# A change to a kernel

A Trainium2 kernel in Tile for eight cores. Each change is traced through the code before it is run; then its result is given, and at the end why.

## The inputs

From the reference program:

~~~python
kernel_name = 'mk_conv_seq_d2_conv_nhwc192_b73fcd'
~~~

The reference program's inputs, by name, type and shape, before any split over the cores:

~~~text
x: bfloat16 [16, 56, 56, 192]
L0_conv_ln1_w: bfloat16 [192]
L0_conv_ln1_b: bfloat16 [192]
L0_conv_qkv_w: bfloat16 [192, 576]
L0_conv_qkv_b: bfloat16 [576]
L0_conv_proj_w: bfloat16 [192, 192]
L0_conv_proj_b: bfloat16 [192]
L0_conv_ln2_w: bfloat16 [192]
L0_conv_ln2_b: bfloat16 [192]
L0_conv_mlp_w1: bfloat16 [192, 768]
L0_conv_mlp_b1: bfloat16 [768]
L0_conv_mlp_w2: bfloat16 [768, 192]
L0_conv_mlp_b2: bfloat16 [192]
L1_conv_x_proj_weight: bfloat16 [4, 44, 192]
L1_conv_dt_projs_weight: bfloat16 [4, 192, 12]
L1_conv_dt_projs_bias: bfloat16 [4, 192]
L1_conv_A_logs: bfloat16 [768, 16]
L1_conv_Ds: bfloat16 [768]
L1_conv_ln_weight: bfloat16 [192]
L1_conv_ln_bias: bfloat16 [192]
~~~

## The kernel

This version passes the check below.

~~~python
import math
from contextlib import ExitStack
import concourse.bass as bass
from concourse import mybir
from concourse.masks import make_identity
F32 = mybir.dt.float32
I32 = mybir.dt.int32
I16 = mybir.dt.int16
BF = mybir.dt.bfloat16
AF = mybir.ActivationFunctionType
OP = mybir.AluOpType
AX = mybir.AxisListType
ET = mybir.EngineType
C = 192
L = 3136
CH = 784
NS = 16
G = 2
LO, HI = slice(0, 64), slice(64, 128)
ALL = slice(0, 128)
def input_shard_spec():
    return {"x": (("core_a", "core_b", "hbm"), None, None, None)}
def kernel(tc, ins, outs):
    Kern(tc, tc.nc, ins, outs[0]).build()
class Kern:
    def __init__(self, tc, nc, ins, out):
        self.tc, self.nc, self.ins, self.out = tc, nc, ins, out
        self.upfront = True
        self.rot = 0
        self.rows_done = 0
    def mm(self, out, lhsT, rhs, start=True, stop=True, **kw):
        self.nc.tensor.matmul(out, lhsT=lhsT, rhs=rhs, start=start, stop=stop, **kw)
    def bank(self, dt=F32):
        return self.psm.tile([128, 512 if dt == F32 else 1024], dt, tag="m", name="pm")
    def acopy(self, out, in_, scale=1.0, bias=None):
        if bias is None:
            self.nc.scalar.activation(out, in_, AF.Copy, scale=scale)
        else:
            self.nc.scalar.activation(out, in_, AF.Identity, scale=scale, bias=bias)
    def ecopy(self, out, in_, bias=None):
        if not self.upfront:
            self.acopy(out, in_, bias=bias)
        elif bias is None:
            self.nc.vector.tensor_copy(out, in_)
        else:
            self.nc.vector.tensor_scalar(out, in_, bias, None, OP.add)
    def build(self):
        tc, nc = self.tc, self.nc
        with ExitStack() as es:
            ec = es.enter_context
            self.cst = ec(tc.tile_pool(name="cst", bufs=1))
            self.dram = ec(tc.tile_pool(name="dram", bufs=1, space=bass.MemoryType.DRAM))
            ec(tc.manual_schedule(engines={ET.PE, ET.Activation, ET.DVE, ET.Pool}))
            self.sp = ec(tc.tile_pool(name="prep", bufs=1))
            self.idf = self.cst.tile([128, 128], F32, name="idf")
            make_identity(nc, self.idf[:])
            psum = tc.tile_pool(name="psum", bufs=8, space=bass.MemoryType.PSUM)
            self.psm = psum.__enter__()
            self.open_l0(4)
            self.setup_first()
            self.plan()
            g0 = self.preps[0]
            rows = [(img, wi) for img in range(2) for wi in (7, 0, 1, 2, 3, 4, 5, 6)]
            gens, self.rest = [self.l0(*r) for r in rows[:-4]], rows[-4:]
            self.interleave(gens, 4, [self.setup_layer0(), self.setup_scan(), self.wait_for_rows(g0)], apart=6)
            for _ in g0:
                pass
            self.ready = 1
            self.close_l0()
            psum.__exit__(None, None, None)
            self.upfront = False
            self.psm = ec(tc.tile_pool(name="psm", bufs=2, space=bass.MemoryType.PSUM))
            self.psb = ec(tc.tile_pool(name="psb", bufs=1, space=bass.MemoryType.PSUM))
            self.ss = ec(tc.tile_pool(name="scan", bufs=1, reuse_waits="tile"))
            for i in range(2):
                self.yN.append(self.ss.tile([128, L], BF, name="yN0") if i == 0 else self.xT[0])
                self.yX.append(self.ss.tile([128, L], BF, name="yX0") if i == 0 else self.xU[0])
            self.yU.append(self.ss.tile([128, L], BF, name="yU0"))
            self.scan_phase(ec)
    def interleave(self, gens, width, extra=(), apart=0):
        gens, extra = list(gens), list(extra)
        live, since = [], apart
        while gens or live or extra:
            if extra and next(extra[0], "end") == "end":
                extra.pop(0)
            since += 1
            while gens and len(live) < width and since >= apart:
                live.append(gens.pop(0))
                since = 0
            live = [g for g in live if next(g, "end") != "end"]
    def wait_for_rows(self, gen):
        while self.rows_done < 3:
            yield
        yield from gen
    def setup_first(self):
        nc, ins, cst = self.nc, self.ins, self.cst
        self.loads = {}
        for wi in (7, 0, 1, 2, 3)[:4]:
            self.load(0, wi)
        w = self.w = lambda n: ins[n][:]
        names = ["ln1w", "ln1b", "ln2w", "ln2b", "projb", "b2"]
        full = ["L0_conv_ln1_w", "L0_conv_ln1_b", "L0_conv_ln2_w", "L0_conv_ln2_b", "L0_conv_proj_b", "L0_conv_mlp_b2"]
        vr = self.lp.tile([18, 192], BF, name="vr")
        for i, n in enumerate(full):
            nc.scalar.dma_start(out=vr[i:i + 1, :], in_=w(n).unsqueeze(0))
        nc.scalar.dma_start(out=vr[6:9, :], in_=w("L0_conv_qkv_b").rearrange("(a c) -> a c", a=3))
        nc.scalar.dma_start(out=vr[9:13, :], in_=w("L1_conv_Ds").rearrange("(a c) -> a c", a=4))
        nc.scalar.dma_start(out=vr[13:17, :], in_=w("L1_conv_dt_projs_bias"))
        nc.scalar.dma_start(out=vr[17:18, :], in_=w("L1_conv_ln_weight").unsqueeze(0))
        names += ["qb", "kb", "vb"] + ["D%d" % k for k in range(4)] + ["dtb%d" % k for k in range(4)] + ["lnw"]
        self.vr = vr
        b1r = self.lp.tile([6, 128], BF, name="b1r")
        nc.scalar.dma_start(out=b1r[:], in_=w("L0_conv_mlp_b1").rearrange("(a c) -> a c", a=6))
        self.b1r = b1r
        vb = cst.tile([128, 2, 18], BF, name="vb")
        vf = cst.tile([128, 2, 18], F32, name="vf")
        b1f = cst.tile([128, 6], F32, name="b1f")
        self.vbt, self.vft, self.b1f = vb, vf, b1f
        col = lambda n: (0 if n[-1] == "L" else 1, names.index(n[:-1]))
        self.vb = lambda n, sl=ALL: vb[sl, col(n)[0], col(n)[1]:col(n)[1] + 1]
        self.vf = lambda n, sl=ALL: vf[sl, col(n)[0], col(n)[1]:col(n)[1] + 1]
        q = w("L0_conv_qkv_w")
        self.qkvl = cst.tile([128, 576], BF, name="qkvl")
        self.qkvu = cst.tile([128, 576], BF, name="qkvu")
        nc.vector.memset(self.qkvu[HI, :], 0.0)
        for t, r, e in ((self.qkvl, slice(0, 128), nc.sync), (self.qkvu[LO, :], slice(128, 192), nc.scalar)):
            e.dma_start(out=t[:, 0:192], in_=q[r, 0:192])
            e.dma_start(out=t[:, 192:256], in_=q[r, 320:384])
            e.dma_start(out=t[:, 256:384], in_=q[r, 192:320])
            e.dma_start(out=t[:, 384:576], in_=q[r, 384:576])
        p = w("L0_conv_proj_w")
        self.prl = cst.tile([128, 256], BF, name="prl")
        self.pru = cst.tile([128, 256], BF, name="pru")
        nc.vector.memset(self.pru[HI, :], 0.0)
        for t, r in ((self.prl, slice(0, 128)), (self.pru[LO, :], slice(128, 192))):
            nc.sync.dma_start(out=t[:, 0:192], in_=p[r, :])
            nc.sync.dma_start(out=t[:, 192:256], in_=p[r, 128:192])
        w1 = w("L0_conv_mlp_w1")
        self.w1l = cst.tile([128, 768], BF, name="w1l")
        self.w1u = cst.tile([128, 768], BF, name="w1u")
        nc.vector.memset(self.w1u[HI, :], 0.0)
        nc.sync.dma_start(out=self.w1l[:], in_=w1[0:128, :])
        nc.scalar.dma_start(out=self.w1u[LO, :], in_=w1[128:192, :])
        w2 = w("L0_conv_mlp_w2").rearrange("(a p) c -> p a c", p=128)
        self.w2 = cst.tile([128, 6, 256], BF, name="w2")
        nc.sync.dma_start(out=self.w2[:, :, 0:192], in_=w2)
        nc.scalar.dma_start(out=self.w2[:, :, 192:256], in_=w2[:, :, 128:192])
        self.xw = self.lp.tile([44, 4, 192], BF, name="xw")
        nc.sync.dma_start(out=self.xw[:], in_=w("L1_conv_x_proj_weight").rearrange("k c d -> c k d"))
        self.dwl = self.lp.tile([128, 4, 12], BF, name="dwl")
        self.dwu = self.lp.tile([64, 4, 12], BF, name="dwu")
        dw = w("L1_conv_dt_projs_weight")
        nc.sync.dma_start(out=self.dwl[:], in_=dw[:, 0:128, :].rearrange("k d r -> d k r"))
        nc.sync.dma_start(out=self.dwu[:], in_=dw[:, 128:192, :].rearrange("k d r -> d k r"))
        self.alg = self.lp.tile([128, 6, 16], BF, name="alg")
        al = w("L1_conv_A_logs").rearrange("(k d) n -> d k n", k=4)
        nc.sync.dma_start(out=self.alg[:, 0:4], in_=al[0:128])
        for j in range(2):
            for e, sl in enumerate((LO, HI)):
                nc.sync.dma_start(out=self.alg[sl, 4 + j], in_=al[128:192, 2 * j + e])
        self.lnbrow = cst.tile([128, 192], BF, name="lnbrow")
        nc.gpsimd.memset(self.lnbrow[:], 0.0)
        nc.sync.dma_start(out=self.lnbrow[0:1, :], in_=w("L1_conv_ln_bias").unsqueeze(0))
        idf = self.idf
        ident = self.ident = cst.tile([128, 128], BF, name="ident")
        nc.vector.tensor_copy(ident[:], idf[:])
        self.mhalf = cst.tile([98, 4], F32, name="mhalf")
        nc.vector.memset(self.mhalf[:], -0.5)
        self.id56 = cst.tile([128, 56], BF, name="id56")
        nc.vector.tensor_copy(self.id56[LO, :], ident[LO, 0:56])
        nc.vector.tensor_copy(self.id56[HI, :], ident[HI, 64:120])
        self.ones = cst.tile([128, 128], BF, name="ones")
        nc.vector.memset(self.ones[:], 1.0)
        cl = self.cl = cst.tile([128, 256], BF, name="cl")
        cu = cst.tile([128, 256], BF, name="cu")
        nc.vector.memset(cl[:], -1.0)
        nc.vector.memset(cu[:], -1.0)
        nc.vector.tensor_scalar(cl[:, 0:128], idf[:], 192.0, -1.0, OP.mult, OP.add)
        for c0 in (128, 192):
            nc.vector.tensor_scalar(cu[LO, c0:c0 + 64], idf[LO, 0:64], 192.0, -1.0, OP.mult, OP.add)
            nc.vector.tensor_scalar(cu[HI, c0:c0 + 64], idf[HI, 64:128], 192.0, -1.0, OP.mult, OP.add)
        self.cun = cst.tile([128, 256], BF, name="cun")
        self.cux = cst.tile([128, 256], BF, name="cux")
        for t, sl, z in ((self.cun, LO, HI), (self.cux, HI, LO)):
            nc.vector.tensor_copy(t[sl, :], cu[sl, :])
            nc.vector.memset(t[z, :], 0.0)
        self.onesu = cst.tile([128, 1], BF, name="onesu")
        nc.vector.memset(self.onesu[LO, :], 1.0)
        nc.vector.memset(self.onesu[HI, :], 0.0)
        self.row1 = cst.tile([128, 98], BF, name="row1")
        nc.vector.memset(self.row1[:], 0.0)
        nc.vector.memset(self.row1[0:1, :], 1.0)
        self.bias = cst.tile([128, 12], F32, name="bias")
        self.xT = [cst.tile([128, L], BF, name="xT%d" % i) for i in range(2)]
        self.xU = [cst.tile([128, L], BF, name="xU%d" % i) for i in range(2)]
        self.yN, self.yX, self.yU = [], [], []
        self.u = [self.sp.tile([128, 7, 2, 64], BF, name="u%d" % i) for i in range(3)]
        self.upar = 0
        self.dc = [self.sp.tile([128, 7, 2, 64], BF, name="dc%d" % i) for i in range(2)]
        self.uT = [self.sp.tile([128, 7, 2, 128], BF, name="uT%d" % i) for i in range(4)]
        self.utpar = 0
        self.uTbusy = [False] * 4
        self.A = cst.tile([128, 6, 16], F32, name="A")
        self.dtb = cst.tile([128, 6], F32, name="dtb")
        self.wdcl = cst.tile([128, 4, 128], BF, name="wdcl")
        self.wdcu = cst.tile([128, 4, 128], BF, name="wdcu")
        self.wdt = cst.tile([128, 4, 256], BF, name="wdt")
        self.diagD = cst.tile([128, 2, 128], BF, name="diagD")
        self.diagW = cst.tile([128, 2, 128], BF, name="diagW")
        self.carry = [cst.tile([128, NS], F32, name="carry%d" % t) for t in range(3)]
    def setup_layer0(self):
        nc = self.nc
        ident, qkvl, qkvu, bias = self.ident, self.qkvl, self.qkvu, self.bias
        p = self.bank(BF)
        nc.tensor.transpose(p[:, 0:18], self.vr[:, 0:128], ident[0:18, 0:18])
        nc.tensor.transpose(p[LO, 18:36], self.vr[:, 128:192], ident[0:18, 0:18])
        nc.tensor.transpose(p[HI, 18:36], self.vr[:, 128:192], ident[0:18, 0:18])
        nc.tensor.transpose(p[:, 36:42], self.b1r[:, :], ident[0:6, 0:6])
        nc.vector.tensor_copy(self.vbt[:].rearrange("p a b -> p (a b)"), p[:, 0:36])
        nc.vector.tensor_copy(self.vft[:].rearrange("p a b -> p (a b)"), p[:, 0:36])
        nc.vector.tensor_copy(self.b1f[:], p[:, 36:42])
        yield
        scale = (C // 6) ** -0.5
        pt = self.bank()
        j = [0]
        def fold(wl, wu, c0, m, vl, vu):
            o = pt[0:m, j[0]:j[0] + 1]
            j[0] += 1
            self.mm(o, wl[:, c0:c0 + m], vl, True, False)
            self.mm(o, wu[:, c0:c0 + m], vu, False, True)
            return o
        bl, bu = self.vb("ln1bL"), self.vb("ln1bU")
        bbf = self.cst.tile([128, 2], BF, name="bbf")
        nc.vector.memset(bbf[HI, 1:2], 0.0)
        o = [fold(qkvl, qkvu, c0, m, bl, bu) for c0, m in ((0, 128), (128, 128), (256, 128), (384, 128), (512, 64))]
        nc.vector.tensor_scalar(bias[:, 0:1], o[0], self.vf("qbL"), scale, OP.add, OP.mult)
        nc.vector.tensor_scalar(bias[LO, 1:2], o[1][LO], self.vf("qbU", LO), scale, OP.add, OP.mult)
        nc.vector.tensor_scalar(bias[HI, 1:2], o[1][HI], self.vf("kbU", HI), None, OP.add)
        nc.vector.tensor_scalar(bias[:, 2:3], o[2], self.vf("kbL"), None, OP.add)
        nc.vector.tensor_scalar(bbf[:, 0:1], o[3], self.vf("vbL"), None, OP.add)
        nc.vector.tensor_scalar(bbf[LO, 1:2], o[4], self.vf("vbU", LO), None, OP.add)
        for d, n, sl in ((qkvl, "ln1wL", ALL), (qkvu, "ln1wU", ALL)):
            nc.vector.tensor_scalar(d[:, 0:192], d[:, 0:192], self.vf(n, sl), scale, OP.mult, OP.mult)
            nc.vector.tensor_scalar(d[:, 192:576], d[:, 192:576], self.vf(n, sl), None, OP.mult)
        yield
        o = [fold(self.prl, self.pru, c0, 128, bbf[:, 0:1], bbf[:, 1:2]) for c0 in (0, 128)]
        nc.vector.tensor_scalar(bias[:, 4:5], o[0], self.vf("projbL"), None, OP.add)
        nc.vector.tensor_scalar(bias[:, 5:6], o[1], self.vf("projbU"), None, OP.add)
        bl, bu = self.vb("ln2bL"), self.vb("ln2bU")
        j0 = j[0]
        for i in range(6):
            fold(self.w1l, self.w1u, i * 128, 128, bl, bu)
        nc.vector.tensor_tensor(bias[:, 6:12], pt[:, j0:j0 + 6], self.b1f[:], OP.add)
        nc.vector.tensor_scalar(self.w1l[:], self.w1l[:], self.vf("ln2wL"), None, OP.mult)
        nc.vector.tensor_scalar(self.w1u[:], self.w1u[:], self.vf("ln2wU"), None, OP.mult)
        yield
    def setup_scan(self):
        nc, ident, idf = self.nc, self.ident, self.idf
        for t in (self.wdcl, self.wdcu, self.wdt, *self.u, *self.dc, *self.uT):
            nc.gpsimd.memset(t[:], 0.0)
        for k in range(4):
            p = self.bank(BF)
            nc.tensor.transpose(p[:, 0:44], self.xw[:, k, 0:128], ident[0:44, 0:44])
            nc.tensor.transpose(p[LO, 64:108], self.xw[:, k, 128:192], ident[0:44, 0:44])
            nc.tensor.transpose(p[HI, 64:108], self.xw[:, k, 128:192], ident[0:44, 0:44])
            nc.tensor.transpose(p[0:12, 128:256], self.dwl[:, k, :], ident[:, :])
            nc.tensor.transpose(p[0:12, 256:320], self.dwu[:, k, :], ident[LO, LO])
            yield
            us = LO if k % 2 == 0 else HI
            for o, ps, wdc in ((0, ALL, self.wdcl), (64, us, self.wdcu)):
                nc.vector.tensor_copy(wdc[ps, k, 0:12], p[ps, o:o + 12])
                nc.vector.tensor_copy(wdc[ps, k, 32:48], p[ps, o + 28:o + 44])
                nc.vector.tensor_copy(wdc[ps, k, 64:80], p[ps, o + 12:o + 28])
            nc.vector.tensor_copy(self.wdt[0:12, k, 0:128], p[0:12, 128:256])
            o = 128 if k % 2 == 0 else 192
            nc.vector.tensor_copy(self.wdt[0:12, k, o:o + 64], p[0:12, 256:320])
            yield
        nc.scalar.activation(self.A[:], self.alg[:], AF.Exp)
        nc.vector.tensor_scalar(self.A[:], self.A[:], -1.0, None, OP.mult)
        nc.vector.tensor_copy(self.dtb[:, 0:4], self.vft[:, 0, 13:17])
        for j in range(2):
            nc.vector.tensor_copy(self.dtb[LO, 4 + j:5 + j], self.vf("dtb%dU" % (2 * j), LO))
            nc.vector.tensor_copy(self.dtb[HI, 4 + j:5 + j], self.vf("dtb%dU" % (2 * j + 1), HI))
        dsum = self.cst.tile([128, 2], F32, name="dsum")
        nc.vector.tensor_reduce(dsum[:], self.vft[:, :, 9:13], axis=AX.X, op=OP.add)
        nc.vector.memset(self.diagD[:, 1], 0.0)
        nc.vector.tensor_scalar(self.diagD[:, 0], idf[:], dsum[:, 0:1], None, OP.mult)
        nc.vector.tensor_scalar(self.diagD[LO, 1], idf[LO, :], dsum[LO, 1:2], None, OP.mult)
        nc.vector.memset(self.diagW[:, 1], 0.0)
        nc.vector.tensor_scalar(self.diagW[:, 0], idf[:], self.vf("lnwL"), None, OP.mult)
        nc.vector.tensor_scalar(self.diagW[LO, 1], idf[LO, :], self.vf("lnwU", LO), None, OP.mult)
        yield
    def open_l0(self, n):
        self._l0 = self.tc.tile_pool(name="l0_%d" % n, bufs=1, **({} if n > 1 else {"reuse_waits": "tile"}))
        self.lp = lp = self._l0.__enter__()
        self.lb = n
        self.l0par = 0
        self.qwl = [lp.tile([128, 8, 64], BF, name="qwl%d" % i) for i in range(n)]
        self.qku = [lp.tile([128, 8, 64], BF, name="qku%d" % i) for i in range(n)]
        self.kel = [lp.tile([128, 4, 8, 49], BF, name="kel%d" % i) for i in range(n)]
        self.keu = [lp.tile([128, 2, 8, 49], BF, name="keu%d" % i) for i in range(n)]
        self.oeu = [lp.tile([128, 7, 59], BF, name="oeu%d" % i) for i in range(n)]
        for i in range(n):
            for t in (self.qwl[i], self.qku[i], self.kel[i], self.keu[i], self.oeu[i]):
                self.nc.gpsimd.memset(t[:], 0.0)
    def close_l0(self):
        self._l0.__exit__(None, None, None)
    def load(self, img, wi):
        nc = self.nc
        x = self.ins["x"]
        h0 = (7 * wi + 3) % 56
        xt = self.lp.tile([98, 4, 256], BF, tag="xt", name="xt", bufs=2 if self.lb == 1 else self.lb)
        for d, f in ((slice(0, 192), slice(0, 192)), (slice(192, 256), slice(128, 192))):
            if wi < 7:
                src = x[img, h0:h0 + 7].rearrange("h w c -> (h w) c").rearrange("(q p) c -> p q c", p=98)
                nc.sync.dma_start(out=xt[:, :, d], in_=src[:, :, f])
            else:
                sa = x[img, 52:56].rearrange("h w c -> (h w) c")[:, f]
                sb = x[img, 0:3].rearrange("h w c -> (h w) c")[:, f]
                nc.sync.dma_start(out=xt[:, 0:2, d], in_=sa[0:196].rearrange("(q p) c -> p q c", p=98))
                nc.sync.dma_start(out=xt[0:28, 2, d], in_=sa[196:224])
                nc.sync.dma_start(out=xt[28:98, 2, d], in_=sb[0:70])
                nc.sync.dma_start(out=xt[:, 3, d], in_=sb[70:168])
        self.loads[(img, wi)] = xt
    def rstd(self, var, scale, eps, n4=4):
        nc, lp = self.nc, self.lp
        v = lp.tile([98, 4], F32, tag="lv", name="lv", bufs=self.lb)
        rt = lp.tile([98, 4], F32, tag="lr", name="lr", bufs=self.lb)
        nc.scalar.activation(v[:], var, AF.Copy, scale=scale, bias=eps)
        yield
        nc.gpsimd.tensor_tensor(rt[:], v[:], self.mhalf[:], OP.pow)
        yield
        return rt
    def ln(self, terms, outl, outu, rdt=BF):
        nc, lp = self.nc, self.lp
        xcl = lp.tile([128, 392], BF, tag="xnl", name="xcl", bufs=self.lb)
        xcu = lp.tile([128, 392], BF, tag="xnu", name="xcu", bufs=self.lb)
        sl = lp.tile([128, 392], BF, tag="sql", name="sql", bufs=self.lb)
        su = lp.tile([128, 392], BF, tag="squ", name="squ", bufs=self.lb)
        for xc, s, cs in ((xcl, sl, slice(0, 128)), (xcu, su, slice(128, 256))):
            p = self.bank()
            for i, (kind, ap) in enumerate(terms):
                wt = {"l": self.cl, "n": self.cun, "x": self.cux}[kind]
                self.mm(p[:, 0:392], wt[:, cs], ap, i == 0, i == len(terms) - 1)
            yield
            self.acopy(xc[:], p[:, 0:392], scale=1.0 / 192.0)
            nc.scalar.activation(s[:], p[:, 0:392], AF.Square, scale=1.0 / 192.0)
        yield
        p = self.bank()
        for q in range(4):
            qs = slice(98 * q, 98 * q + 98)
            self.mm(p[0:98, q:q + 1], sl[:, qs], self.ones[:, 0:1], True, False)
            self.mm(p[0:98, q:q + 1], su[:, qs], self.onesu[:, :], False, True)
        yield
        rt = yield from self.rstd(p[0:98, 0:4], 1.0 / 192.0, 1e-5)
        p = self.bank()
        for q in range(4):
            self.mm(p[:, 98 * q:98 * q + 98], rt[:, q:q + 1].broadcast_to([98, 128]), self.idf[0:98, 0:98])
        yield
        r = lp.tile([128, 392], rdt, tag="rr", name="rr", bufs=self.lb)
        self.acopy(r[:], p[:, 0:392])
        yield
        e = nc.gpsimd if rdt == BF else nc.vector
        e.tensor_mul(outl, xcl[:], r[:])
        e.tensor_mul(outu, xcu[:], r[:])
        yield
    def l0(self, img, wi, nxt=None):
        nc, lp = self.nc, self.lp
        B1, B2 = self.lb, 2 * self.lb
        h0 = (7 * wi + 3) % 56
        if (img, wi) not in self.loads:
            self.load(img, wi)
            yield
        xt = self.loads.pop((img, wi))
        st = lp.tile([98, 4, 6], F32, tag="st", name="st", bufs=B1)
        mv = lp.tile([98, 4, 2], F32, tag="mv", name="mv", bufs=B1)
        for q in range(4):
            nc.vector.bn_stats(st[:, q], xt[:, q, 0:192])
        for q in range(4):
            nc.vector.bn_aggr(mv[:, q], st[:, q])
        p = self.bank(BF)
        for q in range(4):
            nc.tensor.transpose(p[:, q * 98:(q + 1) * 98], xt[:, q, 0:128], self.ident[0:98, 0:98])
        for q in range(4):
            nc.tensor.transpose(p[:, 392 + q * 98:392 + (q + 1) * 98], xt[:, q, 128:256], self.ident[0:98, 0:98])
        yield
        xl = lp.tile([128, 392], BF, tag="xl", name="xl", bufs=B1)
        xu = lp.tile([128, 392], BF, tag="xu", name="xu", bufs=B1)
        self.ecopy(xl[:], p[:, 0:392])
        self.ecopy(xu[:], p[:, 392:784])
        rt = yield from self.rstd(mv[:, :, 1], 1.0, 1e-5)
        xn = xt
        for q in range(4):
            nc.vector.tensor_scalar(xn[:, q], xt[:, q], mv[:, q, 0:1], rt[:, q:q + 1], OP.subtract, OP.mult)
        yield
        p = self.bank(BF)
        for q in range(4):
            nc.tensor.transpose(p[:, q * 98:(q + 1) * 98], xn[:, q, 0:128], self.ident[0:98, 0:98])
        for q in range(4):
            nc.tensor.transpose(p[:, 392 + q * 98:392 + (q + 1) * 98], xn[:, q, 128:256], self.ident[0:98, 0:98])
        yield
        xnl = lp.tile([128, 8, 49], BF, tag="xnl", name="xnl", bufs=B1)
        xnu = lp.tile([128, 8, 49], BF, tag="xnu", name="xnu", bufs=B1)
        for dst, o in ((xnl, 0), (xnu, 392)):
            a3 = p[:, o:o + 392].rearrange("p (r w) -> p r w", w=56)
            d4 = dst[:].rearrange("p j (r c) -> p r j c", c=7)
            self.ecopy(d4[:, :, 0:7], a3[:, :, 3:52].rearrange("p r (j c) -> p r j c", c=7))
            self.ecopy(d4[:, :, 7, 0:4], a3[:, :, 52:56])
            self.ecopy(d4[:, :, 7, 4:7], a3[:, :, 0:3])
        yield
        if nxt is not None:
            self.load(*nxt)
        par = self.l0par % self.lb
        self.l0par += 1
        qwl, qku, kel, keu, oeu = self.qwl[par], self.qku[par], self.kel[par], self.keu[par], self.oeu[par]
        fl = xnl[:].rearrange("p j q -> p (j q)")
        fu = xnu[:].rearrange("p j q -> p (j q)")
        kl = lp.tile([128, 8, 49], BF, tag="sql", name="kl", bufs=B1)
        def proj(c0):
            p = self.bank()
            self.mm(p[:, 0:392], self.qkvl[:, c0:c0 + 128], fl, True, False)
            self.mm(p[:, 0:392], self.qkvu[:, c0:c0 + 128], fu, False, True)
            return p[:, 0:392].rearrange("p (j q) -> p j q", q=49)
        a = proj(128)
        yield
        self.acopy(qku[:, :, 0:49], a, bias=self.bias[:, 1:2])
        a = proj(256)
        yield
        for h in range(2):
            nc.sync.dma_start(out=keu[32 * h:32 * h + 32, h], in_=qku[64 + 32 * h:96 + 32 * h, :, 0:49])
        self.acopy(kl[:], a, bias=self.bias[:, 2:3])
        a = proj(0)
        yield
        for h in range(4):
            nc.sync.dma_start(out=kel[32 * h:32 * h + 32, h], in_=kl[32 * h:32 * h + 32])
        self.acopy(qwl[:, :, 0:49], a, bias=self.bias[:, 0:1])
        oel = lp.tile([128, 7, 59], BF, tag="oel", name="oel", bufs=B1)
        H = lp.tile([128, 2892], BF, tag="H", name="H", bufs=B1)
        vs = [H[0:49, 384 * i:384 * i + 384] for i in range(2)]
        prs = [H[:, 768 + 294 * i:768 + 294 * i + 294].rearrange("p (h k) -> p h k", h=6) for i in range(2)]
        pTs = [H[0:49, 1356 + 768 * i:1356 + 768 * i + 768] for i in range(2)]
        def mm_v(j):
            p = self.bank()
            for e in range(2):
                o = p[0:49, e * 192:(e + 1) * 192]
                self.mm(o, xnl[:, j + e, :], self.qkvl[:, 384:576], True, False)
                self.mm(o, xnu[:, j + e, :], self.qkvu[:, 384:576], False, True)
            return p
        def ev_v(p, i):
            self.acopy(vs[i], p[0:49, 0:384])
            return vs[i].rearrange("p (e c) -> p e c", e=2)
        def mm_s(j):
            p = self.bank()
            for e in range(2):
                sl = slice(64 * e, 64 * e + 64)
                self.mm(p[sl, 0:196], qwl[:, j + e, :], kel[:, :, j + e, :])
                self.mm(p[sl, 196:294], qku[:, j + e, :], keu[:, :, j + e, :])
            return p
        def ev_max(p):
            nm = lp.tile([128, 6], F32, tag="nm", name="nm", bufs=B2)
            nc.vector.tensor_reduce(nm[:], p[:, 0:294].rearrange("p (h k) -> p h k", h=6), axis=AX.X, op=OP.max, negate=True)
            return nm
        def ev_exp(p, nm, i):
            s3 = p[:, 0:294].rearrange("p (h k) -> p h k", h=6)
            pr = prs[i]
            for h in range(6):
                nc.scalar.activation(pr[:, h], s3[:, h], AF.Exp, bias=nm[:, h:h + 1])
            return pr
        def norm(pr):
            es = lp.tile([128, 6], F32, tag="es", name="es", bufs=B2)
            nc.vector.tensor_reduce(es[:], pr, axis=AX.X, op=OP.add)
            nc.vector.reciprocal(es[:], es[:])
            nc.gpsimd.tensor_mul(pr, pr, es[:].unsqueeze(2).broadcast_to([128, 6, 49]))
        def mm_t(pr):
            p = self.bank(BF)
            for h in range(6):
                nc.tensor.transpose(p[0:49, h * 128:(h + 1) * 128], pr[:, h], self.ident[:, :])
            return p
        def ev_t(p, i):
            self.ecopy(pTs[i], p[0:49, 0:768])
            return pTs[i].rearrange("p (h q) -> p h q", h=6)
        def mm_o(p, i, v, pT):
            for h in range(6):
                sl = slice(32 * (h % 4), 32 * (h % 4) + 32)
                for e in range(2):
                    c0 = 256 * (h // 4) + 128 * i + 64 * e
                    self.mm(p[sl, c0:c0 + 49], v[:, e, 32 * h:32 * h + 32], pT[:, h, 64 * e:64 * e + 49])
        for j in (0, 4):
            p = mm_v(j)
            yield
            va = ev_v(p, 0)
            p = mm_s(j)
            yield
            nm = ev_max(p)
            yield
            pa = ev_exp(p, nm, 0)
            p = mm_v(j + 2)
            yield
            vb_ = ev_v(p, 1)
            norm(pa)
            p = mm_s(j + 2)
            yield
            nm = ev_max(p)
            yield
            pb = ev_exp(p, nm, 1)
            p = mm_t(pa)
            yield
            ta = ev_t(p, 0)
            norm(pb)
            yield
            p = mm_t(pb)
            yield
            tb = ev_t(p, 1)
            yield
            p = self.bank()
            mm_o(p, 0, va, ta)
            mm_o(p, 1, vb_, tb)
            yield
            c0 = 7 * j + 3
            for dst, sl, o in ((oel, ALL, 0), (oeu, LO, 256)):
                src = p[sl, o:o + 256].rearrange("p (a q) -> p a q", a=4)[:, :, 0:49].rearrange("p a (r c) -> p a r c", c=7)
                self.ecopy(dst[sl, :, c0:c0 + 28].rearrange("p r (a c) -> p a r c", c=7), src)
        yield
        nc.gpsimd.tensor_copy(oel[:, :, 0:3], oel[:, :, 56:59])
        nc.gpsimd.tensor_copy(oeu[:, :, 0:3], oeu[:, :, 56:59])
        yield
        x1l = lp.tile([128, 392], BF, tag="x1l", name="x1l", bufs=B1)
        x1u = lp.tile([128, 392], BF, tag="x1u", name="x1u", bufs=B1)
        for x1, x0, c0, b in ((x1l, xl, 0, 4), (x1u, xu, 128, 5)):
            p = self.bank()
            self.mm(p[:, 0:392], self.ident[:, :], x0[:], True, False)
            self.mm(p[:, 0:392], self.prl[:, c0:c0 + 128], oel[:, :, 0:56], False, False)
            self.mm(p[:, 0:392], self.pru[:, c0:c0 + 128], oeu[:, :, 0:56], False, True)
            yield
            self.ecopy(x1[:], p[:, 0:392], bias=self.bias[:, b:b + 1])
        yield
        x2l = lp.tile([128, 392], BF, tag="sql", name="x2l", bufs=B1)
        x2u = lp.tile([128, 392], BF, tag="squ", name="x2u", bufs=B1)
        yield from self.ln([("l", x1l[:]), ("n", x1u[:])], x2l[:], x2u[:])
        hf = H[:, 0:2352]
        h1 = hf.rearrange("p (a b) -> p a b", a=6)
        for i in range(6):
            p = self.bank()
            self.mm(p[:, 0:392], self.w1l[:, i * 128:(i + 1) * 128], x2l[:], True, False)
            self.mm(p[:, 0:392], self.w1u[:, i * 128:(i + 1) * 128], x2u[:], False, True)
            if i % 2 == 1:
                yield
            self.acopy(h1[:, i], p[:, 0:392], bias=self.bias[:, 6 + i:7 + i])
        yield
        nc.scalar.activation(hf, hf, AF.Gelu)
        yield "heavy"
        pieces = [(0, 7, h0)] if wi < 7 else [(0, 4, 52), (4, 7, 0)]
        for c0, x1 in ((0, x1l), (128, x1u)):
            p = self.bank()
            self.mm(p[:, 0:392], self.ident[:, :], x1[:], True, False)
            for i in range(6):
                self.mm(p[:, 0:392], self.w2[:, i, c0:c0 + 128], h1[:, i], False, i == 5)
            yield
            for a, b, d in pieces:
                s = p[:, 56 * a:56 * b]
                if c0 == 0:
                    self.ecopy(self.xT[img][:, 56 * d:56 * (d + b - a)], s, bias=self.vf("b2L"))
                else:
                    self.ecopy(self.xU[img][LO, 56 * d:56 * (d + b - a)], s[LO], bias=self.vf("b2U", LO))
                    self.ecopy(self.xU[img][HI, 0:L].rearrange("p (w h) -> p h w", h=56)[:, d:d + b - a],
                               s[HI].rearrange("p (r w) -> p r w", w=56), bias=self.vf("b2U", HI))
        self.rows_done += 1
        yield
    def tview(self, buf, k, c, r0, nr):
        if k % 2 == 0:
            o = (14 * c + r0) * 56
            return buf[:, o:o + nr * 56].rearrange("p (r w) -> p r w", w=56)
        v = buf[:, 0:L].rearrange("p (h w) -> p w h", w=56)
        return v[:, 14 * c + r0:14 * c + r0 + nr, :]
    def plan(self):
        self.groups, self.blocks, self.preps = [], [], []
        def add(img, c, tiles):
            gi = len(self.groups)
            self.groups.append((img, c, tiles))
            self.preps.append(self.prep(gi))
            for t in tiles:
                self.blocks.append((gi, t))
        add(0, 0, [("T", 0)])
        add(0, 0, [("U", 0, 1), ("T", 1)])
        for c in range(1, 4):
            add(0, c, [("T", 0), ("U", 0, 1), ("T", 1)])
        for c in (3, 2, 1, 0):
            add(0, c, [("T", 3), ("U", 2, 3), ("T", 2)])
        for c in range(4):
            add(1, c, [("T", 0), ("U", 0, 1), ("T", 1)])
        for c in (3, 2):
            add(1, c, [("T", 3), ("U", 2, 3), ("T", 2)])
        for c in (1, 0):
            add(1, c, [("T", 3), ("U", 2, 3)])
        for c in (1, 0):
            add(1, c, [("T", 2)])
        self.res = [dict() for _ in self.groups]
    def prep(self, gi):
        nc, sp = self.nc, self.sp
        img, c, tiles = self.groups[gi]
        res = self.res[gi]
        XT, XU = self.xT[img], self.xU[img]
        ks = []
        for t in tiles:
            for k in t[1:]:
                if k not in ks:
                    ks.append(k)
        for k in ks:
            dc = self.dc[k % 2]
            for hf in range(2):
                p = self.bank()
                o = p[:, 0:392]
                self.mm(o, self.wdcl[:, k], self.tview(XT, k, c, 7 * hf, 7), True, False)
                o0 = c * CH + 392 * hf
                us = LO if gi == 0 else ALL
                self.mm(o, self.wdcu[us, k], XU[us, o0:o0 + 392], False, True)
                yield
                self.acopy(dc[:, :, hf, 0:56], o.rearrange("p (s w) -> p s w", w=56))
            cd = self.dram.tile([NS, CH], BF, tag="cd%d" % (k % 2), name="cd", bufs=3)
            for hf in range(2):
                nc.sync.dma_start(out=cd[:, 392 * hf:392 * hf + 392].rearrange("n (s w) -> n s w", w=56), in_=dc[32:48, :, hf, 0:56])
            yield
            bt = sp.tile([128, 7, NS], F32, tag="bt%d" % (k % 2), name="bt", bufs=3)
            p = self.bank()
            for s in range(7):
                self.mm(p[:, s * NS:(s + 1) * NS], dc[:, s].rearrange("p e w -> p (e w)"), self.ident[:, 64:80])
            yield
            self.acopy(bt[:].rearrange("p s n -> p (s n)"), p[:, 0:7 * NS])
            res[k] = (dc, cd, bt)
        dts = []
        for t in tiles:
            dt = sp.tile([128, CH], F32, tag="dt", name="dt", bufs=5)
            dts.append(dt)
            ti = t[1] if t[0] == "T" else 4 + t[1] // 2
            for hf in range(2):
                p = self.bank()
                sl = slice(392 * hf, 392 * hf + 392)
                if t[0] == "T":
                    self.mm(p[:, 0:392], self.wdt[:, t[1], 0:128], res[t[1]][0][:, :, hf, 0:56])
                else:
                    for e, k in enumerate(t[1:]):
                        self.mm(p[:, 0:392], self.wdt[:, k, 128:256], res[k][0][:, :, hf, 0:56], e == 0, e == 1)
                yield
                self.acopy(dt[:, sl], p[:, 0:392], bias=self.dtb[:, ti:ti + 1])
        for dt in dts:
            nc.scalar.activation(dt[:], dt[:], AF.Softplus)
        yield "heavy"
        us_ = []
        for t, dt in zip(tiles, dts):
            u = self.u[self.upar % 3]
            self.upar += 1
            us_.append(u)
            o = u[:].rearrange("p s e w -> p e s w")[:, :, :, 0:56]
            xv = self.tview(XT, t[1], c, 0, 14) if t[0] == "T" else self.tview(XU, 0, c, 0, 14)
            nc.gpsimd.tensor_tensor(o, dt[:].rearrange("p (e s w) -> p e s w", e=2, s=7),
                                    xv.rearrange("p (e s) w -> p e s w", e=2), OP.mult)
            yield
        yield
        yield
        for t, dt, u in zip(tiles, dts, us_):
            slot = self.utpar % 4
            self.utpar += 1
            while self.uTbusy[slot]:
                yield "wait"
            self.uTbusy[slot] = True
            p = self.bank(BF)
            for s in range(7):
                nc.tensor.transpose(p[:, s * 128:(s + 1) * 128], u[:, s].rearrange("p e w -> p (e w)"), self.ident[:, :])
            yield
            uT = self.uT[slot]
            for e, ps in enumerate((LO, HI)):
                self.acopy(uT[ps, :, e, :], p[ps, 0:896].rearrange("p (s d) -> p s d", s=7))
            res[t] = (dt, uT, slot)
        yield
    def make_diag(self, bt, n, idx):
        nc = self.nc
        d = self.ss.tile([128, 7, 56], BF, tag="dg", name="dg", bufs=26)
        if idx % 4 != 3:
            nc.gpsimd.tensor_tensor(d[:], self.id56[:].unsqueeze(1).broadcast_to([128, 7, 56]),
                                    bt[:, :, n:n + 1].broadcast_to([128, 7, 56]), OP.mult)
        else:
            for s in range(7):
                nc.scalar.activation(d[:, s], self.id56[:], AF.Copy, scale=bt[:, s, n:n + 1])
        return d
    def scan_phase(self, ec):
        nc, sp, tc = self.nc, self.ss, self.tc
        blocks, groups = self.blocks, self.groups
        nb = len(blocks)
        its = [(bi, n) for bi in range(nb) for n in range(NS)]
        T = len(its)
        atile, btile, htile, gtile, ytile, cbc, dgt = {}, {}, {}, {}, {}, {}, {}
        didx = [0]
        done, queued = set(), []
        LC, LD, LE, LB = 6, 6, 4, 2
        self.fq = []
        state = {"cool": 0}
        self.open_l0(1)
        rest = self.rest
        self.load(*rest[0])
        l0q = [self.l0(*r, rest[i + 1] if i + 1 < len(rest) else None) for i, r in enumerate(rest)]
        due = [i for i, (bi, n) in enumerate(its) if groups[blocks[bi][0]][0] == 1][0] - 56
        state.update(credit=0.0, units=len(rest) * 52)
        def l0_unit():
            v = next(l0q[0], "end")
            state["units"] -= 1
            if v != "end":
                return v
            l0q.pop(0)
            if not l0q:
                self.close_l0()
                self.lp = ec(tc.tile_pool(name="fin", bufs=1, reuse_waits="tile"))
                self.lb = 2
                self.yN[1:], self.yX[1:] = [self.xT[0]], [self.xU[0]]
                self.yU.append(self.lp.tile([128, L], BF, name="yU1"))
        def final_unit():
            while self.fq:
                v = next(self.fq[0], "end")
                if v != "end":
                    return v
                self.fq.pop(0)
            return None
        def prep_to(gi):
            while self.ready <= min(gi, len(groups) - 1):
                while groups[self.ready][0] == 1 and l0q:
                    l0_unit()
                for v in self.preps[self.ready]:
                    assert v != "wait", "blocks in preparation exceed the buffers"
                self.ready += 1
        def prep_unit(gi):
            if self.ready >= len(groups) or self.ready > gi + (2 if len(groups[self.ready][2]) == 1 else 1):
                return None
            if groups[self.ready][0] == 1 and l0q:
                return None
            v = next(self.preps[self.ready], "end")
            if v == "end":
                self.ready += 1
                return None
            return v
        def info(i):
            bi, n = its[i]
            gi, t = blocks[bi]
            img, c, _ = groups[gi]
            return bi, n, gi, t, img, c, self.res[gi]
        def stage_c(i):
            bi, n, gi, t, img, c, res = info(i)
            cb = sp.tile([128, G, CH], BF, tag="cb", name="cb", bufs=4)
            for k, us in ((t[1], ALL),) if t[0] == "T" else zip(t[1:], (LO, HI)):
                m = us.stop - us.start
                nc.sync.dma_start(out=cb[us], in_=res[k][1][n:n + G].unsqueeze(0).broadcast_to([m, G, CH]))
            cbc[i // G] = cb
        def stage_d(i):
            bi, n, gi, t, img, c, res = info(i)
            for k in t[1:]:
                if (gi, k, n) not in dgt:
                    dgt[(gi, k, n)] = self.make_diag(res[k][2], n, didx[0])
                    didx[0] += 1
        def stage_e(i):
            bi, n, gi, t, img, c, res = info(i)
            a = sp.tile([128, CH], F32, tag="a", name="a", bufs=5)
            ti = t[1] if t[0] == "T" else 4 + t[1] // 2
            nc.scalar.activation(a[:], res[t][0][:], AF.Exp, scale=self.A[:, ti, n:n + 1])
            atile[i] = a
        def stage_b(i):
            bi, n, gi, t, img, c, res = info(i)
            uT = res[t][1]
            b = self.psb.tile([128, 1024], F32, tag="b", name="b", bufs=2)
            for s in range(7):
                for e in range(2):
                    c0 = 120 + 392 * e + 56 * s
                    if t[0] == "T":
                        self.mm(b[:, c0:c0 + 56], uT[:, s, e, :], dgt[(gi, t[1], n)][:, s])
                    else:
                        for k, us in zip(t[1:], (LO, HI)):
                            self.mm(b[us, c0:c0 + 56], uT[:, s, e, us], dgt[(gi, k, n)][:, s])
            btile[i] = b
            if n == NS - 1:
                self.uTbusy[res[t][2]] = False
        def cidx(t):
            return 2 if t[0] == "U" else t[1] % 2
        def stage_s(i):
            bi, n, gi, t, img, c, res = info(i)
            if n % G == 0:
                htile[i // G] = sp.tile([128, G, CH], BF, tag="h", name="h", bufs=4)
            h = htile[i // G]
            a, b = atile.pop(i), btile.pop(i)
            rev = t[1] >= 2
            first = c == (3 if rev else 0)
            sl = slice(None, None, -1) if rev else slice(None)
            init = 0.0 if first else self.carry[cidx(t)][:, n:n + 1]
            nc.vector.tensor_tensor_scan(h[:, n % G, :][:, sl], a[:, :][:, sl], b[:, 120:904][:, sl], init, OP.mult, OP.add)
        def stage_g(i):
            bi, n, gi, t, img, c, res = info(i)
            q = i // G
            h = htile.pop(q)
            rev = t[1] >= 2
            if c != (0 if rev else 3):
                e = 0 if rev else CH - 1
                nc.scalar.activation(self.carry[cidx(t)][:, n + 1 - G:n + 1].unsqueeze(2), h[:, :, e:e + 1], AF.Copy)
            g = sp.tile([128, G, CH], BF, tag="g", name="g", bufs=4)
            eng = nc.vector if q % 4 == 3 else nc.gpsimd
            eng.tensor_mul(g[:].rearrange("p g l -> p (g l)"), h[:].rearrange("p g l -> p (g l)"), cbc.pop(q)[:].rearrange("p g l -> p (g l)"))
            gtile[q] = g
        def stage_y(i):
            bi, n, gi, t, img, c, res = info(i)
            acc = self.yU[img] if t[0] == "U" else (self.yN, self.yX)[t[1] % 2][img]
            cs = slice(c * CH, (c + 1) * CH)
            if n == 0:
                y = ytile[bi] = self.psb.tile([128, 1024], F32, tag="y", name="y", bufs=1)
                w = None
                if t[1] == 0:
                    w, src = (self.diagD[:, 0], self.xT[img]) if t[0] == "T" else (self.diagD[:, 1], self.xU[img])
                elif t[1] >= 2:
                    w, src = self.ident[:, :], acc
                if w is not None:
                    self.mm(y[:, 64:512], w, src[:, c * CH:c * CH + 448], True, False)
                    self.mm(y[:, 512:848], w, src[:, c * CH + 448:c * CH + 784], True, False)
            y = ytile[bi]
            g = gtile[i // G]
            start = n == 0 and t == ("T", 1)
            stop = n == NS - 1
            self.mm(y[:, 64:512], self.ident[:, :], g[:, n % G, 0:448], start, stop)
            self.mm(y[:, 512:848], self.ident[:, :], g[:, n % G, 448:784], start, stop)
            if n == NS - 1:
                self.acopy(acc[:, cs], ytile.pop(bi)[:, 64:848])
                done.add((img, c, t))
                if img == 1 and t[-1] in (2, 3):
                    for cc in (3, 2, 1, 0):
                        if cc not in queued and (1, cc, ("T", 2)) in done and (1, 0, ("T", 3)) in done and (1, 0, ("U", 2, 3)) in done:
                            queued.append(cc)
                            self.fq += [self.final(1, cc, hf) for hf in range(2)]
                if t == ("T", 2):
                    if img == 0 and c == 0:
                        self.fq += [self.final(img, cc, hf) for cc in range(4) for hf in range(2)]
        if True:
            prep_to(0)
            LY = 7
            for i in range(-LC, T + LY + 1):
                j = i + LC
                if j < T and j % G == 0:
                    prep_to(blocks[its[j][0]][0])
                    stage_c(j)
                j = i + LD
                if 0 <= j < T:
                    stage_d(j)
                if 0 <= i < T:
                    stage_s(i)
                j = i + LB
                if 0 <= j < T:
                    stage_b(j)
                if 0 <= i < T:
                    gi = blocks[its[i][0]][0]
                    if state["cool"] > 0:
                        state["cool"] -= 1
                    else:
                        v = [prep_unit(gi)]
                        if len(groups[gi][2]) < 2:
                            v.append(prep_unit(gi))
                        if l0q:
                            state["credit"] += max(0.3, state["units"] / max(1, due - i))
                            while l0q and state["credit"] >= 1.0:
                                v.append(l0_unit())
                                state["credit"] -= 1.0
                        else:
                            v.append(final_unit())
                        if "heavy" in v:
                            state["cool"] = 2
                j = i - 1
                if 0 <= j < T and j % G == G - 1:
                    stage_g(j)
                j = i - LY
                if 0 <= j < T:
                    stage_y(j)
                j = i + LE
                if 0 <= j < T:
                    stage_e(j)
            self.upfront = True
            self.interleave(self.fq, 2)
    def final(self, img, c, hf):
        nc, tc, lp = self.nc, self.tc, self.lp
        o = c * CH + hf * 392
        r0 = 14 * c + 7 * hf
        tr = lambda buf, ps: buf[ps, 0:L].rearrange("p (w h) -> p h w", h=56)[:, r0:r0 + 7, :]
        yN, yX, yU = self.yN[img], self.yX[img], self.yU[img]
        fl = lp.tile([128, 392], BF, tag="sql", name="fl", bufs=2)
        fu = lp.tile([128, 392], BF, tag="squ", name="fu", bufs=2)
        yield from self.ln([("l", yN[:, o:o + 392]), ("l", tr(yX, ALL)),
                            ("n", yU[:, o:o + 392]), ("x", tr(yU, ALL))], fl[:], fu[:], F32)
        ot = lp.tile([98, 4, 192], BF, tag="ot", name="ot", bufs=2)
        for q in range(0, 4, 2):
            p = self.bank()
            for e in range(2):
                pp = p[0:98, e * 192:(e + 1) * 192]
                a = fl[:, :].rearrange("p (t q) -> p q t", q=4)[:, q + e]
                b = fu[:, :].rearrange("p (t q) -> p q t", q=4)[:, q + e]
                self.mm(pp, self.row1[:, :], self.lnbrow[:, :], True, False)
                self.mm(pp[:, 0:128], a, self.diagW[:, 0], False, False)
                self.mm(pp[:, 128:192], b, self.diagW[:, 1, 0:64], False, True)
            yield
            self.acopy(ot[:, q:q + 2].rearrange("p q c -> p (q c)"), p[0:98, 0:384])
        yield
        dst = self.out.rearrange("(r i) h w c -> i r (h w) c", i=2)[img, :, o:o + 392]
        dst = dst.rearrange("r (p q) c -> p r (q c)", q=4)
        yield from self.gather(ot, dst)
    def gather(self, ot, dst):
        nc, tc, lp = self.nc, self.tc, self.lp
        every = lp.tile([98, 8, 768], BF, tag="every", name="every", bufs=1)
        with tc.collective(replica_groups=[list(range(8))], shared_outs=[every[:]], sems=1) as cc:
            (recv,) = cc.sems
            cc.remote_dma_broadcast_einops(every[:], ot[:].rearrange("p q c -> p (q c)"), remote_sem=recv, repeat="R p f -> S p R f")
            for _ in range(0 if self.upfront else 6):
                yield
            cc.wait_inc(recv, 16, acquire=[every[:]])
        nc.sync.dma_start(out=dst, in_=every[:])
        yield
~~~

## The check

Each version is built for the chip and then run in the instruction-level simulator with its race detector on. The run must end, and the outputs must be finite and agree with the reference within bounds. A version can fail by a data race, a semaphore race, a deadlock, NaN or inf, wrong values, a read of memory that it has not written, or a refusal by the build. The simulator fills memory that was never written with NaN and refuses most reads of bytes that still belong to an earlier tile. Tile gives a tile its slot at its first write; tiles of one tag take their slots in the order in which the code first writes them, while other ready work may be reordered; a deadlock over slots is found when the kernel is built. The race detector takes semaphore waits and drains, with what follows from them, as order. Queue order serves between TensorE's matmuls and transposes, except in the row-tile case below; on another engine it does not order a compute instruction's write after an earlier compute instruction's read, whatever the distance. It also counts as data races, when nothing orders them, two engines on one PSUM bank and 32-partition quadrant, reads included; two matmuls from different row tiles of one tiling mode into one bank and quadrant; and two Pool instructions in which different Q7 cores both read or both write the same 16 partitions, the cores being counted from each operand's start partition. A wait on an engine's compute instruction covers its earlier compute instructions. Most reads of SBUF or PSUM bytes last written under another tensor's name are refused, padding included.

## Change 1, to the kernel above

~~~diff
--- before.py
+++ after.py
@@ -692,7 +692,7 @@
         didx = [0]
         done, queued = set(), []
         LC, LD, LE, LB = 6, 6, 4, 2
-        self.fq = []
+        self.fq, self.sends = [], []
         state = {"cool": 0}
         self.open_l0(1)
         rest = self.rest
@@ -862,6 +862,9 @@
                                 state["credit"] -= 1.0
                         else:
                             v.append(final_unit())
+                            if len(self.fq) > 2:
+                                v.append(final_unit())
+                            self.send_unit()
                         if "heavy" in v:
                             state["cool"] = 2
                 j = i - 1
@@ -874,7 +877,12 @@
                 if 0 <= j < T:
                     stage_e(j)
             self.upfront = True
-            self.interleave(self.fq, 2)
+            live = []
+            while self.fq or live or self.sends:
+                while self.fq and len(live) < 2:
+                    live.append(self.fq.pop(0))
+                live = [g for g in live if next(g, "end") != "end"]
+                self.send_unit()
     def final(self, img, c, hf):
         nc, tc, lp = self.nc, self.tc, self.lp
         o = c * CH + hf * 392
@@ -885,8 +893,12 @@
         fu = lp.tile([128, 392], BF, tag="squ", name="fu", bufs=2)
         yield from self.ln([("l", yN[:, o:o + 392]), ("l", tr(yX, ALL)),
                             ("n", yU[:, o:o + 392]), ("x", tr(yU, ALL))], fl[:], fu[:], F32)
-        ot = lp.tile([98, 4, 192], BF, tag="ot", name="ot", bufs=2)
+        dst = self.out.rearrange("(r i) h w c -> i r (h w) c", i=2)[img, :, o:o + 392]
+        dst = dst.rearrange("r (p q) c -> p r (q c)", q=4)
         for q in range(0, 4, 2):
+            while len(self.sends) > 4:
+                yield
+            ot = lp.tile([98, 2, 192], BF, tag="ot", name="ot", bufs=6)
             p = self.bank()
             for e in range(2):
                 pp = p[0:98, e * 192:(e + 1) * 192]
@@ -896,18 +908,19 @@
                 self.mm(pp[:, 0:128], a, self.diagW[:, 0], False, False)
                 self.mm(pp[:, 128:192], b, self.diagW[:, 1, 0:64], False, True)
             yield
-            self.acopy(ot[:, q:q + 2].rearrange("p q c -> p (q c)"), p[0:98, 0:384])
-        yield
-        dst = self.out.rearrange("(r i) h w c -> i r (h w) c", i=2)[img, :, o:o + 392]
-        dst = dst.rearrange("r (p q) c -> p r (q c)", q=4)
-        yield from self.gather(ot, dst)
+            self.acopy(ot[:].rearrange("p q c -> p (q c)"), p[0:98, 0:384])
+            self.sends.append(self.gather(ot, dst[:, :, q * 192:(q + 2) * 192]))
+        yield
+    def send_unit(self):
+        if self.sends and next(self.sends[0], "end") == "end":
+            self.sends.pop(0)
     def gather(self, ot, dst):
         nc, tc, lp = self.nc, self.tc, self.lp
-        every = lp.tile([98, 8, 768], BF, tag="every", name="every", bufs=1)
+        every = lp.tile([98, 8, 384], BF, tag="every", name="every", bufs=2)
         with tc.collective(replica_groups=[list(range(8))], shared_outs=[every[:]], sems=1) as cc:
             (recv,) = cc.sems
             cc.remote_dma_broadcast_einops(every[:], ot[:].rearrange("p q c -> p (q c)"), remote_sem=recv, repeat="R p f -> S p R f")
-            for _ in range(0 if self.upfront else 6):
+            for _ in range(2):
                 yield
             cc.wait_inc(recv, 16, acquire=[every[:]])
         nc.sync.dma_start(out=dst, in_=every[:])
~~~

### Trace

1. Hunks, in order.
 - `self.fq, self.sends = [], []`: a new Python list of gather generators.
 - Scan loop: a second `final_unit()` when `len(self.fq) > 2`, and one `send_unit()` per non-cool tick. Touches PSUM tag "m" (2 banks), pool "fin" and the collectives.
 - Tail: a hand-written width-2 loop replaces `self.interleave(self.fq, 2)` and also drives sends.
 - `final`: `dst` moves up. `ot` becomes `[98, 2, 192]` with bufs 6, one per pair of q, behind a throttle `while len(self.sends) > 4`.
 - `send_unit` and `gather`: `every` becomes `[98, 8, 384]` with bufs 2. There are two yields before `cc.wait_inc(recv, 16, ...)`, in the tail as well.

2. Shapes and indices. For q=0, `p[0:98, 0:384]` is copied into `ot` viewed as [98, 384]. The broadcast "R p f -> S p R f" fills `every` as [98, 8, 384]. `dst` is [98, 8, 768] with columns (q c), so q=0 gives 0:384 and q=2 gives 384:768. Together they cover 768 columns once. The matmul side still indexes `q + e` in 0..3. `ot` and the `dst` slice are arguments evaluated at the call, so the later rebinding of `ot` does not reach an earlier generator. Values line up.

3. Space in pool "fin", which coexists with cst, prep and scan. Tiles are rounded to 32 bytes per partition.
 - cst: four x tensors 25088, weights (qkv 2304, pr 1024, w1 3072, w2 3072) 9472, wdc and wdt 4096, cl/cu/cun/cux 2048, diags 1024, idf 512, ident 256, ones 256, lnbrow 384, A 384, row1 224, carry 192, vb+vf+b1f 288, id56 128, bias 64, and mhalf, onesu, dtb, bbf, dsum at 32 each, 160. Sum 44576.
 - prep: u 5376, dc 3584, uT 14336, bt 2688, dt 15680. Sum 41664.
 - scan: three y tensors 18816, dg 800×26 = 20800, cb, h and g 12544 each, a 15680. Sum 92928.
 - fin: yU1 6272, xnl/xnu/sql/squ 6400, lv and lr 128, rr 3136, ot 768×6 = 4608, every 6144×2 = 12288. Sum 32832.
 The total is 212000. The Trainium skill (SBUF) puts the usable size at about 208 KiB, roughly 212,800. So about 800 bytes remain; the old total was 210464. It fits on the printed allocations; any unseen allocation inside the collective helper is not counted.

4. Can `ot` run out of its six slots in program order? An `ot` is first written by `acopy`, just before its append. One final: the check passes at length at most 4, so the write happens with at most 4 entries queued. Two finals in the tail: A and B both pass at length 4. On the next turn A writes at 4 and appends (5), meets the check for q=2 and yields; B writes at 5 and appends (6). At B's write five gathers are unfinished, so its tile is the sixth. An entry is popped only after its remote DMA and wait have been issued, so the seventh-back tile's reader always stands earlier in the code. Six slots match the worst count exactly.

5. Does the throttle ever stop for good? A gather takes four `next` calls: start, idle, wait plus output DMA, end. `send_unit` runs every tail iteration, and the loop condition includes `self.sends`. A stalled final holds no PSUM bank, because the `while` stands before `p = self.bank()`. In the scan loop a stalled `final_unit` returns None and the tick goes on to `send_unit`. No Python-level stop exists.

6. Do the extra final units overfill "m"? A final holds one bank across a yield, as does the active prep. In a tick with two final units the order can be: prep reads its pP and writes pP2; final writes p1; then reads p1 and writes p2. If slots were taken strictly in rotation, p2 would want pP2's bank. Tile allocates from a free pool, though, and p1's reader is already issued, so p1's bank serves. In program order at most two are live. In the tail two finals hold one each, with prep finished. No cycle comes from here.

7. Shared tags in the tail: `fl` and ln's `sl` both use "sql" with two slots. A and B write slA, slB, then flA, flB after the sums have been read. When A ends, `live` is [B, C] with B served first. C needs nine steps of `ln` before writing flC, and it can reuse slC's own slot. B gets the first chance at every drop of `len(self.sends)`, so its fl reads precede C's on PE. The rotation closes.

8. Are the bytes of `ot` and `every` initialised? `acopy` writes all 384 columns on 98 partitions. `pp` covers 0:192 and 192:384, with the start matmul over all 192 columns of each half. The two e groups run one after the other, so the second start loses nothing that still accumulates. `every` receives eight R blocks before `acquire` and the output DMA. Nothing is read unwritten.

9. Overlap of collectives: could collective n+1 increment the semaphore that n waits on? Only `self.sends[0]` is advanced, and the next starts after the previous has left its `with`, so sends are strictly serial in the code, in the same order on all cores. Two `every` slots mean that n+1 need not wait for n's output DMA, so a peer may be ready earlier than with one slot. Each `with tc.collective(..., sems=1)` obtains its own semaphore scope; how the builder recycles it is not printed. The printed lines show no wait fed by two collectives, but this is the least certain place.

10. Does the wait count still hold? `wait_inc(recv, 16)` goes with eight senders into one receive; the halved free size changes neither partition count nor sender count. Scan work issued between send and wait already sat inside an open collective with the former six yields. Two yields in the tail add only ln and matmul work on tiles other than this `ot` and this `every`.

11. Output DMA and reuse: `every` slot n+2 reuses slot n, whose reader `nc.sync.dma_start` is issued before n is popped, so Tile has the reader on record. The two halves of a final write disjoint columns of `out`. Finals cover disjoint `o` ranges.

12. Weighing: no access was found unordered, no slot cycle, and space fits by about 800 bytes. The riskiest new access is the remote write into the second `every` slot while the previous one drains. It is closed, as far as printed, by `shared_outs=[every[:]]` together with serial `self.sends[0]`. Remaining doubt lies in semaphore recycling and the thin SBUF margin. The forecast is a pass.

Verdict before the run: it passes the check (chance of passing: 69 in 100).

### Result

The version passed the check.

## Why change 1 passed

A near version deadlocked:

~~~text
concourse.bass_interp.DeadlockException: Deadlock detected!
Tile cb_20550 (needed by I-20551, InstDMACopy from kernel.py::749) is waiting for a slot of tag 'cb' (without tag= or offset=, a tile's tag is its name) of pool 'scan' (bufs=4); all of that tag's slots are held by cb_20263, cb_20339, cb_20402, cb_20473.
Tile ot_20495 (needed by I-20503, InstActivation from kernel.py::37) is waiting for a slot of tag 'ot' (without tag= or offset=, a tile's tag is its name) of pool 'fin' (bufs=6); all of that tag's slots are held by ot_19823, ot_20047, ot_20079, ot_20251, ot_20283, ot_20461.
[cut]
~~~

From that version to this one:

~~~diff
--- before.py
+++ after.py
@@ -897,4 +897,6 @@
         dst = dst.rearrange("r (p q) c -> p r (q c)", q=4)
         for q in range(0, 4, 2):
+            while len(self.sends) > 4:
+                yield
             ot = lp.tile([98, 2, 192], BF, tag="ot", name="ot", bufs=6)
             p = self.bank()
@@ -919,5 +921,5 @@
             (recv,) = cc.sems
             cc.remote_dma_broadcast_einops(every[:], ot[:].rearrange("p q c -> p (q c)"), remote_sem=recv, repeat="R p f -> S p R f")
-            for _ in range(5):
+            for _ in range(2):
                 yield
             cc.wait_inc(recv, 16, acquire=[every[:]])
~~~

The easiest place to break is the six `ot` slots. A slot is first written by `self.acopy(ot[:]...)` on Activation, whose order `manual_schedule` fixes, and is given back once the broadcast in a later `send_unit` has read it. If a seventh `ot` write stands ahead of the oldest tile's broadcast, Activation waits for a broadcast that stands later in the code.

`while len(self.sends) > 4: yield`, placed before the tile and the PSUM bank, prevents this. Two finals can both pass at 4; the queue then reaches 6, and the second write meets five queued gathers, so six slots suffice. A stalled final holds no bank, and `send_unit` still runs.

The near version lacks this line and takes `range(5)`. Each gather then needs seven `next` calls, 14 per final, while a final takes 12 resumptions, two per tick while `len(self.fq) > 2`. The backlog then grows by about one gather per final, and nothing holds it below six. Its message shows that: `ot_20495`, wanted by Activation I-20503, waits while six `ot` tiles hold the tag. `cb_20550` likely waits as a consequence, the scan's Exp standing behind I-20503.

`range(2)` cuts a gather to four calls, which slows the growth. No run with only one of the two hunks is shown. The slot rule comes from the message and Tile's first-write allocation; the bound comes from the code.

On a chip. No chip run of this version is shown, and a pass in the simulator leaves that open.

The trace in hindsight. The forecast was right, and step 4 decided it: at most five queued gathers at a write, so the tile is the sixth, with the readers of the tiles before those five earlier in the code. Step 5's four calls and step 3's 212000 bytes recount correctly.

Step 1, "per non-cool tick", is false: `send_unit` stands in the `else` of `if l0q`, so it runs only once `l0q` is empty. Step 7, "nine steps of `ln` before writing flC", is false: eight yields precede the write, which falls in the ninth call.

Step 9 rested on unprinted semaphore recycling, and step 3 on no unseen allocation in the helper. The pass settles both for this build and simulator only.

To carry over. When a change queues generators that hold pool tiles until a later send, count the most tiles written ahead of the oldest tile's reader in code order, every producer already past the throttle included, against `bufs`.
